# A change to a kernel

A Trainium2 kernel in Tile for eight cores. Each change is traced through the code before it is run; then its result is given, and at the end why.

## The inputs

From the reference program:

~~~python
kernel_name = 'mk_seq_postln_d2_jaxref_r8_a54be9'
~~~

The reference program's inputs, by name, type and shape, before any split over the cores:

~~~text
L0_attn_x: bfloat16 [2, 512, 512]
L0_attn_wq: bfloat16 [512, 4096]
L0_attn_wk: bfloat16 [512, 1024]
L0_attn_wv: bfloat16 [512, 1024]
L0_attn_wo: bfloat16 [4096, 512]
L0_ffn_W_gate: bfloat16 [1376, 512]
L0_ffn_W_up: bfloat16 [1376, 512]
L0_ffn_W_down: bfloat16 [512, 1376]
L1_attn_Wq: bfloat16 [512, 512]
L1_attn_Wk: bfloat16 [512, 128]
L1_attn_Wv: bfloat16 [512, 128]
L1_attn_Wo: bfloat16 [512, 512]
L1_ffn_weight: bfloat16 [512, 512]
L1_ffn_lora_A: bfloat16 [8, 512, 16]
L1_ffn_lora_B: bfloat16 [8, 16, 512]
L1_ffn_gw1: bfloat16 [32, 512]
L1_ffn_gb1: bfloat16 [32]
L1_ffn_ln_gamma: bfloat16 [32]
L1_ffn_ln_beta: bfloat16 [32]
L1_ffn_gw2: bfloat16 [8, 32]
L1_ffn_gb2: bfloat16 [8]
~~~

## The kernel

This version passes the check below. Parts that the changes do not touch are left out, as marked.

~~~python
import contextlib
import math
import ml_dtypes
import numpy as np
import concourse.bass as bass
from concourse import mybir
from concourse.kernels.custom_comms.mesh import (
    tile_mesh_allgather_device,
    tile_mesh_alltoall_device,
)
A = mybir.AluOpType
AF = mybir.ActivationFunctionType
AX = mybir.AxisListType
BF = mybir.dt.bfloat16
F32 = mybir.dt.float32
F16 = mybir.dt.float16
RG = [list(range(8))]
ALL8 = ("core_a", "core_b", "hbm")
NEG = -1.0e30
EPS = 1e-5
DEBUG = None
def input_shard_spec():
    return {
        "L0_attn_wq": (None, ALL8),
        "L0_attn_wk": (None, ALL8),
        "L0_attn_wv": (None, ALL8),
        "L0_ffn_W_gate": ("core_a", ("core_b", "hbm")),
        "L0_ffn_W_up": ("core_a", ("core_b", "hbm")),
        "L0_ffn_W_down": (("core_b", "hbm"), "core_a"),
        "L1_ffn_weight": (ALL8, None),
    }
def _bits(a, half):
    a = a.astype(np.float32)
    return a.astype(np.float16).view(ml_dtypes.bfloat16) if half else a.astype(ml_dtypes.bfloat16)
def _consts():
    parts, off, n = [], {}, 0
    def add(name, a, half=True):
        nonlocal n
        off[name] = (n, n + a.shape[1], half)
        parts.append(_bits(a, half))
        n += a.shape[1]
    p = np.arange(128)
    add("ident", np.eye(128), False)
    add("ident16", np.eye(128))
    r0 = np.zeros((128, 128))
    for d in range(64):
        r0[d + 64, d] = -1.0
        r0[d, d + 64] = 1.0
    add("rot0", r0)
    r1 = np.zeros((128, 128))
    for j in range(4):
        for d in range(8):
            r1[32 * j + d + 8, 32 * j + d] = -1.0
            r1[32 * j + d, 32 * j + d + 8] = 1.0
    add("rot1", r1)
    q, k = p[:, None], p[None, :]
    prev = np.where(k > q, 0.0, NEG)
    own = np.where(k <= q, 0.0, NEG)
    add("mask", np.concatenate([prev, own], 1), False)
    pos = np.arange(512)[None, :]
    inv = 10000.0 ** (-(np.arange(128) % 64) / 64.0)
    add("cos0", np.cos(pos * inv[:, None]))
    add("sin0", np.sin(pos * inv[:, None]))
    pc = np.zeros((128, 1))
    pc[16::32] = -1.0
    add("kcol", np.repeat(pc, 8, 1))
    add("iota8", np.repeat(np.arange(8)[None, :], 128, 0))
    return np.concatenate(parts, 1), off
def _rank_consts():
    out, off = [], {}
    for r in range(8):
        parts, n = [], 0
        def add(name, a, half=True):
            nonlocal n
            off[name] = (n, n + a.shape[1], half)
            parts.append(_bits(a, half))
            n += a.shape[1]
        pos = np.tile(8 * np.arange(64) + r, 2)
        inv = 1.0 / 500000.0 ** (np.arange(0, 16, 2) / 16.0)
        cos = np.zeros((128, 128))
        sin = np.zeros((128, 128))
        for j in range(4):
            for d in range(16):
                cos[32 * j + d] = np.cos(pos * inv[d % 8])
                sin[32 * j + d] = np.sin(pos * inv[d % 8])
        add("cos1", np.repeat(cos, 4, 1))
        add("sin1", np.repeat(sin, 4, 1))
        kk = (8 * np.arange(16)[None, :] + np.arange(8)[:, None]).reshape(-1)
        qq = 8 * np.arange(16) + r
        m1 = np.where(kk[None, :] <= qq[:, None], 0.0, NEG)
        m1 = np.tile(np.repeat(m1, 4, 0), (2, 1))
        add("mask1", np.tile(m1, (1, 2)), False)
        m2 = np.repeat(np.where(kk[:, None] <= qq[None, :], 0.0, NEG), 4, 1)
        add("mask2", np.tile(m2, (1, 4)), False)
        out.append(np.concatenate(parts, 1))
    return np.stack(out), off
def kernel(tc, ins, outs):
    nc = tc.nc
    V, S, G, T = nc.vector, nc.scalar, nc.gpsimd, nc.tensor
# ... lines 100 to 106 left out
    with pool_cm as pool, work_cm as work:
        l0_cm = tc.sbuf_pool(name="l0", bufs=1)
        l0 = l0_cm.__enter__()
        ones = pool.tile([128, 128], BF, name="ones")
        ones4 = pool.tile([128, 512], BF, name="ones4")
        V.memset(ones[:], 1.0)
        G.memset(ones4[:], 1.0)
        pid = nc.sync.partition_id()
        x_sb = l0.tile([128, 8, 512], BF, name="x_sb")
        xv = ins["L0_attn_x"][:, :, :].rearrange("b (n p) d -> p (b n) d", p=128)
        consts = pool.tile([128, cdata.shape[1]], BF, name="consts")
        nid = co["ident16"][1]
        wk = l0.tile([128, 4, 128], BF, name="wk")
        wv = l0.tile([128, 4, 128], BF, name="wv")
        wq = l0.tile([128, 4, 512], BF, name="wq")
# ... lines 122 to 130 left out
        def C(name):
            a, b, half = co[name]
            return consts[:, a:b].bitcast(F16) if half else consts[:, a:b]
        ident = C("ident")
        ident16 = C("ident16")
        wg = l0.tile([128, 2, 6, 128], BF, name="wg")
        wd = l0.tile([128, 6, 128], BF, name="wd")
        w1 = l0.tile([64, 512], BF, name="w1")
        G.memset(wd[:, 5], 0.0)
        for m, nm in enumerate(("L0_ffn_W_gate", "L0_ffn_W_up")):
            src = ins[nm]
            nc.sync.dma_start(out=wg[:, m, 0:5], in_=src[0:640, :].rearrange("(k p) d -> p k d", p=128))
# ... lines 143 to 146 left out
        x_own = pool.tile([128, 512], BF, name="x_own")
# ... lines 148 to 151 left out
        wo = pool.tile([128, 32, 512], BF, name="wo")
# ... lines 153 to 156 left out
        rconst = pool.tile([128, rdata.shape[2]], BF, name="rconst")
        wq1r = pool.tile([128, 4, 512], BF, name="wq1r")
        wk1r = pool.tile([128, 4, 128], BF, name="wk1r")
        wv1 = pool.tile([128, 4, 128], BF, name="wv1")
        wo1 = pool.tile([128, 4, 512], BF, name="wo1")
        lA = pool.tile([128, 4, 8, 16], BF, name="lA")
        lB = pool.tile([128, 512], BF, name="lB")
        gw1 = pool.tile([32, 512], BF, name="gw1")
        gw2 = pool.tile([8, 32], BF, name="gw2")
        gvec = pool.tile([128, 2, 32], BF, name="gvec")
        brow = pool.tile([1, 40], BF, name="brow")
        def RC(name):
            a, b, half = ro[name]
            return rconst[:, a:b].bitcast(F16) if half else rconst[:, a:b]
        def late_loads(after):
            first = nc.sync.dma_start(out=wq1r[:], in_=ins["L1_attn_Wq"][:, :].rearrange("(c p) n -> p c n", p=128))
            tc.add_manual_dep(
# ... lines 174 to 193 left out
        mhalf = pool.tile([128, 1], F32, name="mhalf")
        G.memset(mhalf[:], -0.5)
        wq1 = pool.tile([128, 4, 2, 4, 4, 32], BF, name="wq1")
        wk1 = pool.tile([128, 4, 2, 4, 32], BF, name="wk1")
        G.memset(wq1[:].rearrange("p a b c d e -> p (a b c d e)"), 0.0)
        G.memset(wk1[:].rearrange("p a b c d -> p (a b c d)"), 0.0)
        mpad = pool.tile([128, 2, 4, 128], F16, name="mpad")
        G.memset(mpad[:].rearrange("p a b c -> p (a b c)"), 0.0)
        ksend = pool.tile([128, 2, 128], F16, name="ksend")
        vsend = pool.tile([128, 8, 17], F16, name="vsend")
        G.memset(vsend[:, :, 16], 1.0)
        def mm(o, l, r, start, stop, **kw):
            return T.matmul(o, l, r, start=start, stop=stop, **kw)
        def layernorm(ps, xn):
            st = work.tile([128, 6], F32, tag="ln_st")
            mv = work.tile([128, 2], F32, tag="ln_mv")
            ve = work.tile([128, 1], F32, tag="ln_ve")
            rs = work.tile([128, 1], F32, tag="ln_rs")
            V.bn_stats(st[:], ps)
            V.bn_aggr(mv[:], st[:])
            G.tensor_scalar(ve[:], mv[:, 1:2], EPS, 0.0, A.add, A.add)
            last = G.tensor_tensor(rs[:], ve[:], mhalf[:], A.pow)
            V.tensor_scalar(xn, ps, mv[:, 0:1], rs[:], A.subtract, A.mult)
            return last
        def transpose_x(xn, psT, xT):
            for c in range(4):
                T.transpose(psT[:, c], xn[:, 128 * c:128 * c + 128], ident16)
            V.tensor_copy(xT, psT)
        def emit_out(xn):
            res = l1.tile([128, 8, 512], BF, name="res")
            tile_mesh_allgather_device(tc, res[:], xn, "R p f -> S p R f", replica_groups=RG)
            ov = out[:, :, :].rearrange("b (i r) d -> (b i) r d", r=8)
            nc.sync.dma_start(out=ov[0:64], in_=res[0:64])
            nc.scalar.dma_start(out=ov[64:128], in_=res[64:128])
        xT = l0.tile([128, 4, 1024], BF, name="xT")
        qT = l0.tile([128, 4, 1024], F16, name="qT")
        kT = l0.tile([128, 1024], F16, name="kT")
        Vs = l0.tile([128, 8, 128], F16, name="Vs")
        wsend = l0.tile([128, 2400], BF, name="wsend")
        wall = pool.tile([128, 8, 2400], BF, name="wall")
# ... lines 234 to 236 left out
        gw1T = pool.tile([128, 4, 32], BF, name="gw1T")
        gw2T = pool.tile([32, 8], BF, name="gw2T")
        asend = [l0.tile([128, 8, w], F16, name=f"asend{p}") for p, w in enumerate((256, 128, 128))]
        arecv = [l0.tile([128, 8, w], F16, name=f"arecv{p}") for p, w in enumerate((256, 128, 128))]
        sc0 = 1.0 / math.sqrt(128.0)
        with tc.psum_pool(name="ps0", bufs=1) as pp:
            def tp_tile():
                return pp.tile([128, 512], BF, name="tp", tag="tp", bufs=2)[:]
            def mm_tile():
                return pp.tile([128, 512], F32, name="mm", tag="mm", bufs=2)
            def s_tile():
                return pp.tile([128, 512], F32, name="s", tag="s", bufs=2)
            def warm(k):
                for _ in range(k):
                    mm(wps[:], ones[:], ones4[:], True, True)
            wps = pp.tile([128, 512], F32, name="o", tag="o", bufs=2)
            def x_block(n):
                ps = tp_tile()
                for c in range(4):
                    T.transpose(ps[:, 128 * c:128 * c + 128], x_sb[:, n, 128 * c:128 * c + 128], ident)
                src = ps.rearrange("p (c t) -> p c t", c=4)
                dst = xT[:, :, 128 * n:128 * n + 128]
                if n % 2 == 0:
                    V.tensor_copy(dst, src)
                else:
                    S.copy(dst, src)
            def project(ps, w, hf):
                for c in range(4):
                    mm(ps, w(c), xT[:, c, 512 * hf:512 * hf + 512], c == 0, c == 3)
            def rope(ps, dst, hf, scale, add_engine):
                qs = work.tile([128, 512], F16, tag="qs")
                t1 = work.tile([128, 512], F16, tag="t1")
                t2 = work.tile([128, 512], F16, tag="t2")
                S.activation(qs[:], ps, AF.Copy, scale=scale)
                V.tensor_tensor(t1[:], qs[:], C("cos0"), A.mult)
                def rest():
                    rot = mm_tile()
                    mm(rot[:], C("rot0"), qs[:], True, True)
                    V.tensor_tensor(t2[:], rot[:], C("sin0"), A.mult)
                    add_engine.tensor_tensor(dst, t1[:], t2[:], A.add)
                return rest
            def k_piece(hf):
                ps = s_tile()
                project(ps[:], lambda c: wk[:, c], hf)
                return rope(ps[:], kT[:, 512 * hf:512 * hf + 512], hf, 1.0, V)
            def q_piece(h, hf, first=False):
                ps = s_tile() if first else mm_tile()
                project(ps[:], lambda c: wq[:, c, 128 * h:128 * h + 128], hf)
                return rope(ps[:], qT[:, h, 512 * hf:512 * hf + 512], hf, sc0, V if first else G)
            def v_piece(g):
                ps = s_tile()
                for n in range(4):
                    for c in range(4):
                        b = 4 * g + n
                        mm(ps[:, 128 * n:128 * n + 128], xT[:, c, 128 * b:128 * b + 128], wv[:, c], c == 0, c == 3)
                S.copy(Vs[:, 4 * g:4 * g + 4].rearrange("p a b -> p (a b)"), ps[:])
# ... lines 293 to 318 left out
            def block_lo(m, i):
                return 128 if m % 2 == 0 and i == 0 else 0
            def scores(u):
# ... lines 322 to 324 left out
                negm = work.tile([128, 2], F32, tag="negm", bufs=4)
                sums = work.tile([128, 2], F32, tag="sums", bufs=4)
                rec = work.tile([128, 2], F32, tag="rec", bufs=4)
# ... lines 328 to 330 left out
                ms = work.tile([128, 2, 256], F32, tag="ms", bufs=3)
                P = work.tile([128, 2, 256], F16, tag="P", bufs=3)
                Pn = work.tile([128, 2, 256], F16, tag="Pn", bufs=4)
# ... lines 334 to 348 left out
            def probs_T(u):
# ... lines 350 to 354 left out
                PT = work.tile([128, 512], F16, tag="PT", bufs=3)
# ... lines 356 to 361 left out
            def context(u):
                h, m = units[u]
                PT = state.pop(u)
                o = pp.tile([128, 512], F32, name="o", tag="o", bufs=2)[:, 0:256]
# ... lines 366 to 374 left out
            def out_proj(a, b):
                for k in range(a, b):
                    h, r = divmod(k, 8)
                    at = 128 * h if h < 2 else 0
                    mm(yps[:], arecv[max(h - 1, 0)][:, r, at:at + 128], wo[:, 4 * r + h], False, k == 31)
# ... lines 380 to 399 left out
            for t in range(20):
# ... lines 401 to 409 left out
                if t == 2:
                    tile_mesh_allgather_device(
                        tc, wall[:].rearrange("p r f -> p (r f)").rearrange("p (r f) -> p r f", r=8), wsend[:],
                        "R p f -> S p R f", replica_groups=RG, stream="weights")
                if t == 13:
                    yps = mm_tile()
                    mm(yps[:], ident, x_own[:], True, False)
                with tc.manual_schedule(engines={mybir.EngineType.PE}) if t >= 16 else contextlib.nullcontext():
                    if 3 <= t < 19:
                        probs_T(t - 3)
# ... lines 420 to 423 left out
                if t == 11 or t == 15 or t == 19:
                    g = (t - 11) // 4
                    tile_mesh_alltoall_device(tc, arecv[g][:], asend[g][:], replica_groups=RG, stream=f"heads{g}")
            late_loads(state["mark"])
            out_proj(8, 32)
            x1 = pool.tile([128, 512], F16, name="x1")
            ln1 = layernorm(yps[:], x1[:])
            x1T = pool.tile([128, 4, 128], F16, name="x1T")
            ps = tp_tile()
            transpose_x(x1[:], ps.bitcast(F16).rearrange("p (c t) -> p c t", c=4), x1T[:])
        l0_cm.__exit__(None, None, None)
        l1_cm = tc.sbuf_pool(name="l1", bufs=1, reuse_waits="tile")
        l1 = l1_cm.__enter__()
        if DEBUG == "x1":
            emit_out(x1[:])
            l1_cm.__exit__(None, None, None)
            return
        with tc.psum_pool(name="ps1", bufs=1, reuse_waits="tile") as pp:
            yps = pp.tile([128, 512], F32, tag="y")
            mm(yps[:], ident, x1[:], True, False)
            hT = pool.tile([128, 12, 128], F16, name="hT")
            for g in range(3):
                pg = pp.tile([128, 4, 128], F32, tag="g", bufs=2)
                pu = pp.tile([128, 4, 128], F32, tag="u", bufs=2)
                for m, ps in enumerate((pg, pu)):
                    for q in range(4):
                        fh, k = divmod(4 * g + q, 6)
                        lo = 128 * k if k < 5 else 560
                        for c in range(4):
                            mm(ps[:, q], gu[:, 4 * fh + c, m, lo:lo + 128], x1T[:, c], c == 0, c == 3)
                sg = work.tile([128, 512], F16, tag="sg")
                S.activation(sg[:], pg[:].rearrange("p a b -> p (a b)"), AF.Silu)
                V.tensor_tensor(hT[:, 4 * g:4 * g + 4].rearrange("p a b -> p (a b)"), pu[:].rearrange("p a b -> p (a b)"), sg[:], A.mult)
                for q in range(4):
                    fh, k = divmod(4 * g + q, 6)
                    mm(yps[:], hT[:, 4 * g + q], dT[:, 4 * fh:4 * fh + 4, k, :], False, g == 2 and q == 3)
            x2 = pool.tile([128, 512], F16, name="x2")
            layernorm(yps[:], x2[:])
            x2T = pool.tile([128, 4, 128], F16, name="x2T")
            gps = pp.tile([128, 512], BF, tag="gw")
            for c in range(4):
                T.transpose(gps[:, 32 * c:32 * c + 32], gw1[:, 128 * c:128 * c + 128], ident[0:32, 0:32])
            T.transpose(gps[0:32, 128:136], gw2[:], ident[0:8, 0:8])
            V.tensor_copy(gw1T[:].rearrange("p a b -> p (a b)"), gps[:, 0:128])
            V.tensor_copy(gw2T[:], gps[0:32, 128:136])
            ps = pp.tile([128, 1024], F16, tag="tp")
            transpose_x(x2[:], ps[:, 0:512].rearrange("p (c t) -> p c t", c=4), x2T[:])
        if DEBUG == "x2":
            emit_out(x2[:])
            l1_cm.__exit__(None, None, None)
            return
        with tc.issue_after(ln1.ins):
            for c in range(4):
                for kvh in range(2):
# ... lines 478 to 480 left out
                    )
                G.tensor_copy(wk1[:, c, :, :, 0:16], wk1r[:, c].rearrange("p (v j d) -> p v j d", v=2, j=4))
        kall = l1.tile([128, 8, 256], F16, name="kall")
        vall = l1.tile([128, 8, 136], F16, name="vall")
        kP = l1.tile([128, 2, 8, 128], F16, name="kP")
        q1T = l1.tile([128, 2, 512], F16, name="q1T")
        qaT = l1.tile([128, 2, 512], F16, name="qaT")
        with tc.psum_pool(name="ps2", bufs=1, reuse_waits="tile") as pp:
            kps = pp.tile([128, 256], F32, tag="k")
            for kvh in range(2):
                for c in range(4):
                    mm(kps[:, 128 * kvh:128 * kvh + 128], wk1[:, c, kvh].rearrange("p a b -> p (a b)"), x2T[:, c], c == 0, c == 3)
            vps = pp.tile([128, 128], F32, tag="v")
            for c in range(4):
                mm(vps[:], x2T[:, c], wv1[:, c], c == 0, c == 3)
            V.tensor_copy(vsend[:, :, 0:16], vps[:].rearrange("p (k d) -> p k d", k=8))
            tile_mesh_allgather_device(
                tc, vall[:], vsend[:].rearrange("p k d -> p (k d)"), "R (q i) f -> S (R i) q f",
                sizes={"q": 8, "i": 16}, replica_groups=RG)
            ks = work.tile([128, 256], F16, tag="ks")
            S.copy(ks[:], kps[:])
            kr = pp.tile([128, 256], F32, tag="kr")
            mm(kr[:], C("rot1"), ks[:], True, True)
            t1 = work.tile([128, 256], F16, tag="kt1")
            t2 = work.tile([128, 256], F16, tag="kt2")
            c1 = RC("cos1").rearrange("p (t h) -> p t h", h=4)[:, :, 0]
            s1 = RC("sin1").rearrange("p (t h) -> p t h", h=4)[:, :, 0]
            for kvh in range(2):
                sl = slice(128 * kvh, 128 * kvh + 128)
                V.tensor_tensor(t1[:, sl], ks[:, sl], c1, A.mult)
                V.tensor_tensor(t2[:, sl], kr[:, sl], s1, A.mult)
            V.scalar_tensor_tensor(ksend[:].rearrange("p a b -> p (a b)"), t1[:], C("kcol")[:, 0:1], t2[:], A.add, A.add)
            tile_mesh_allgather_device(
                tc, kall[:], ksend[:].rearrange("p a b -> p (a b)"), "R p f -> S p R f", replica_groups=RG)
            for kvh in range(2):
                qps = pp.tile([128, 512], F32, tag="q", bufs=2)
                qv = qps[:].rearrange("p (t h) -> p h t", h=4)
                for h in range(4):
                    for c in range(4):
                        mm(qv[:, h], wq1[:, c, kvh, h].rearrange("p a b -> p (a b)"), x2T[:, c], c == 0, c == 3)
                qs = work.tile([128, 512], F16, tag="qs")
                S.activation(qs[:], qps[:], AF.Copy, scale=0.25)
                rot = pp.tile([128, 512], F32, tag="rot", bufs=2)
                mm(rot[:], C("rot1"), qs[:], True, True)
                t1 = work.tile([128, 512], F16, tag="t1")
                t2 = work.tile([128, 512], F16, tag="t2")
                V.tensor_tensor(t1[:], qs[:], RC("cos1"), A.mult)
                V.tensor_tensor(t2[:], rot[:], RC("sin1"), A.mult)
                V.tensor_tensor(q1T[:, kvh], t1[:], t2[:], A.add)
            for kvh in range(2):
                V.tensor_copy(
                    kP[:, kvh].rearrange("p q (r i) -> p q r i", r=8),
                    kall[:, :, 128 * kvh:128 * kvh + 128].rearrange("p r (q i) -> p q r i", q=8),
                )
        PT0 = l1.tile([128, 8, 512], F16, name="PT0")
        PT13 = l1.tile([128, 8, 512], F16, name="PT13")
        PT2 = l1.tile([128, 4, 512], F16, name="PT2")
        ctxn = l1.tile([128, 4, 8, 16], F16, name="ctxn")
        ctxT = l1.tile([128, 128, 4], F16, name="ctxT")
        with tc.psum_pool(name="ps3", bufs=1, reuse_waits="tile") as pp:
            def a_tile():
                return pp.tile([128, 2, 512], F32, name="A", tag="A", bufs=2)
            def b_tile():
                return pp.tile([128, 2, 512], F32, name="B", tag="B", bufs=2)
            def pass1(kvh):
                for gs in ((3,), (0, 2), (1,)):
                    for jp in range(2):
                        a = a_tile()
                        segs, o = [], 0
                        for g in gs:
                            segs.append((g, o))
                            o += 128 * (g + 1)
                        for jj in range(2):
                            for x, (g, o) in enumerate(segs):
                                mm(a[:, jj, o + 128 * g:o + 128 * g + 128], ident, RC("mask1")[:, 0:128], x == 0, True, skip_group_check=True)
                        for (g, o) in segs:
                            for jj in range(2):
                                j = 2 * jp + jj
                                for b in range(2):
                                    mm(a[64 * b:64 * b + 64, jj, o:o + 128 * (g + 1)],
                                       q1T[32 * j:32 * j + 32, kvh, 256 * b + 64 * g:256 * b + 64 * g + 64],
                                       kP[32 * j:32 * j + 32, kvh, 4 * b:4 * b + g + 1, :],
                                       False, True, tile_position=(32 * j, 64 * b), skip_group_check=True)
                        for (g, o) in segs:
                            dst = mpad[:, kvh, g].rearrange("p (j d) -> p j d", j=4)[:, 2 * jp:2 * jp + 2, 16:17]
                            V.tensor_reduce(dst, a[:, :, o:o + 128 * (g + 1)], AX.X, A.max)
                mt = a_tile()
                mtb = mt[:, 0].bitcast(F16)[:, 0:512].rearrange("p (b g c) -> p b g c", b=2, g=4)
                for g in range(4):
                    T.transpose(mtb[:, :, g], mpad[:, kvh, g], ident16)
                V.tensor_tensor(qaT[:, kvh], q1T[:, kvh], mt[:, 0].bitcast(F16)[:, 0:512], A.add)
            def sc2(o, kvh, j, b, kb):
                mm(o, kP[32 * j:32 * j + 32, kvh, 4 * b + kb, :],
                   qaT[32 * j:32 * j + 32, kvh, 256 * b + 64 * kb:256 * b + 256],
                   False, True, tile_position=(32 * j, 0), skip_group_check=True)
            def pass2(kvh):
                for jp in range(2):
                    t = b_tile()
                    for jj in range(2):
                        mm(t[:, jj].rearrange("p (b c) -> p b c", b=2)[:, :, 0:64], ident, RC("mask2")[:, 0:128], True, True, skip_group_check=True)
                    for b in range(2):
                        for jj in range(2):
                            sc2(t[:, jj, 256 * b:256 * b + 256], kvh, 2 * jp + jj, b, 0)
                    S.activation(PT0[:, 4 * kvh + 2 * jp:4 * kvh + 2 * jp + 2], t[:], AF.Exp)
                for jp in range(2):
                    t = b_tile()
                    for jj in range(2):
                        mm(t[:, jj, 0:384].rearrange("p (b c) -> p b c", b=2)[:, :, 0:64], ident, RC("mask2")[:, 0:128], True, True, skip_group_check=True)
                        mm(t[:, jj, 384:512], ident, RC("mask2")[:, 0:128], False, True, skip_group_check=True)
                    for b in range(2):
                        for jj in range(2):
                            sc2(t[:, jj, 192 * b:192 * b + 192], kvh, 2 * jp + jj, b, 1)
                            sc2(t[:, jj, 384 + 64 * b:448 + 64 * b], kvh, 2 * jp + jj, b, 3)
                    S.activation(PT13[:, 4 * kvh + 2 * jp:4 * kvh + 2 * jp + 2], t[:], AF.Exp)
            def pass2_kb2():
                for jp in range(2):
                    t = b_tile()
                    for jj in range(2):
                        mm(t[:, jj].rearrange("p (b c) -> p b c", b=4)[:, :, 0:64], ident, RC("mask2"), True, True, skip_group_check=True)
                    for kvh in range(2):
                        for b in range(2):
                            for jj in range(2):
                                o = 256 * kvh + 128 * b
                                sc2(t[:, jj, o:o + 128], kvh, 2 * jp + jj, b, 2)
                    S.activation(PT2[:, 2 * jp:2 * jp + 2], t[:], AF.Exp)
            def pv(kvh):
                t = a_tile()
                o = t[:, 0, 0:272].rearrange("p (j x f) -> p j x f", j=4, x=4)
                first = True
                def one(dst, kv, l, b, kb):
                    nonlocal first
                    mm(dst, l, vall[:, 4 * b + kb, 17 * kv:17 * kv + 17], first, True, skip_group_check=True)
                    first = False
                for j in range(4):
                    kv = 4 * kvh + j
                    for b in range(2):
                        for hf in range(2):
                            one(o[:, j, 2 * b + hf], kv, PT0[:, kv, 256 * b + 128 * hf:256 * b + 128 * hf + 128], b, 0)
                        one(o[:, j, 2 * b + 1], kv, PT13[:, kv, 192 * b + 64:192 * b + 192], b, 1)
                        one(o[:, j, 2 * b + 1], kv, PT2[:, j, 256 * kvh + 128 * b:256 * kvh + 128 * b + 128], b, 2)
                for j in range(4):
                    kv = 4 * kvh + j
                    for b in range(2):
                        one(o[64:128, j, 2 * b], kv, PT13[:, kv, 192 * b:192 * b + 64], b, 1)
                        one(o[64:128, j, 2 * b + 1], kv, PT13[:, kv, 384 + 64 * b:448 + 64 * b], b, 3)
                rec = work.tile([128, 4, 4], F32, tag="rec1")
                V.reciprocal(rec[:], o[:, :, :, 16])
                V.tensor_tensor(
                    ctxn[:, :, 4 * kvh:4 * kvh + 4, :].rearrange("p x j d -> p j x d"), o[:, :, :, 0:16],
                    rec[:].unsqueeze(3).to_broadcast([128, 4, 4, 16]), A.mult)
            pass1(0)
            pass2(0)
            pass1(1)
            pass2(1)
            pass2_kb2()
            pv(0)
            pv(1)
            t = a_tile()
            cps = t[:, 0].bitcast(F16)[:, 0:512]
            for x in range(4):
                T.transpose(cps[:, 128 * x:128 * x + 128], ctxn[:, x].rearrange("p k d -> p (k d)"), ident16)
            V.tensor_copy(ctxT[:].rearrange("p t h -> p (t h)"), cps)
            y = b_tile()
            yps = y[:, 0]
            mm(yps, ident, x2[:], True, False)
            for h in range(4):
                mm(yps, ctxT[:, :, h], wo1[:, h], False, h == 3)
            x3 = pool.tile([128, 512], F16, name="x3")
            layernorm(yps, x3[:])
            x3T = pool.tile([128, 4, 128], F16, name="x3T")
            t = a_tile()
            transpose_x(x3[:], t[:, 0].bitcast(F16)[:, 0:512].rearrange("p (c t) -> p c t", c=4), x3T[:])
        if DEBUG == "x3":
            emit_out(x3[:])
            l1_cm.__exit__(None, None, None)
            return
        with tc.psum_pool(name="ps4", bufs=1, reuse_waits="tile") as pp:
            hp = pp.tile([128, 32], F32, tag="hp")
            mm(hp[:], ones[0:1, :], brow[:, 0:32], True, False)
            for c in range(4):
                mm(hp[:], x3T[:, c], gw1T[:, c], False, c == 3)
            st = work.tile([128, 6], F32, tag="ln_st")
            mv = work.tile([128, 2], F32, tag="ln_mv")
            ve = work.tile([128, 1], F32, tag="ln_ve")
            rs = work.tile([128, 1], F32, tag="ln_rs")
            V.bn_stats(st[:], hp[:])
            V.bn_aggr(mv[:], st[:])
            G.tensor_scalar(ve[:], mv[:, 1:2], EPS, 0.0, A.add, A.add)
            G.tensor_tensor(rs[:], ve[:], mhalf[:], A.pow)
            hn = work.tile([128, 32], F32, tag="hn")
            V.tensor_scalar(hn[:], hp[:], mv[:, 0:1], rs[:], A.subtract, A.mult)
            V.tensor_tensor(hn[:], hn[:], gvec[:, 0], A.mult)
            V.tensor_tensor(hn[:], hn[:], gvec[:, 1], A.add)
            hr = work.tile([128, 32], F16, tag="hr")
            V.tensor_scalar(hr[:], hn[:], 0.0, None, A.max)
            hTp = pp.tile([32, 128], F16, tag="hTp")
            T.transpose(hTp[:], hr[:], ident16)
            hTs = work.tile([32, 128], F16, tag="hTs")
            V.tensor_copy(hTs[:], hTp[:])
            gp = pp.tile([128, 8], F32, tag="gp")
            mm(gp[:], ones[0:1, :], brow[:, 32:40], True, False)
            mm(gp[:], hTs[:], gw2T[:], False, True)
            gs = work.tile([128, 8], F32, tag="gs")
            V.tensor_copy(gs[:], gp[:])
            v8 = work.tile([128, 8], F32, tag="v8")
            i8 = work.tile([128, 8], mybir.dt.uint32, tag="i8")
            i8f = work.tile([128, 2], F32, tag="i8f")
            V.max(v8[:], gs[:])
            V.max_index(i8[:], v8[:], gs[:])
            V.tensor_copy(i8f[:], i8[:, 0:2])
            oh = work.tile([128, 2, 8], BF, tag="oh")
            for k in range(2):
                V.tensor_scalar(oh[:, k], C("iota8"), i8f[:, k:k + 1], None, A.is_equal)
            cp = pp.tile([128, 16], F32, tag="cp")
            mm(cp[:], ones[:], oh[:].rearrange("p a b -> p (a b)"), True, True)
            csend = work.tile([128, 16], F32, tag="csend")
            V.tensor_copy(csend[:], cp[:])
            call = pool.tile([128, 8, 16], F32, name="call")
            tile_mesh_allgather_device(tc, call[:], csend[:], "R p f -> S p R f", replica_groups=RG)
            d12 = work.tile([128, 4], F32, tag="d12")
            V.tensor_tensor(d12[:, 0:1], v8[:, 1:2], v8[:, 0:1], A.subtract)
            S.activation(d12[:, 1:2], d12[:, 0:1], AF.Exp)
            V.tensor_scalar(d12[:, 2:3], d12[:, 1:2], 1.0, None, A.add)
            g2 = work.tile([128, 2], F32, tag="g2")
            V.reciprocal(g2[:, 0:1], d12[:, 2:3])
            V.tensor_tensor(g2[:, 1:2], g2[:, 0:1], d12[:, 1:2], A.mult)
            wgt = work.tile([128, 2, 8], F32, tag="wgt")
            for k in range(2):
                V.tensor_scalar(wgt[:, k], oh[:, k], g2[:, k:k + 1], 1.0 / 16.0, A.mult, A.mult)
            yps = pp.tile([128, 512], F32, tag="y")
            mm(yps[:], ident, x3[:], True, False)
            for c in range(4):
                mm(yps[:], x3T[:, c], wT[:, :, c, :], False, False)
            tmp = pp.tile([128, 128], F32, tag="tmp")
            for c in range(4):
                mm(tmp[:], lA[:, c].rearrange("p e r -> p (e r)"), x3T[:, c], c == 0, c == 3)
            tmps = work.tile([128, 128], F32, tag="tmps")
            S.copy(tmps[:], tmp[:])
            cnt = work.tile([128, 16], F32, tag="cnt")
            V.tensor_reduce(cnt[:], call[:].rearrange("p r f -> p f r"), AX.X, A.add)
            al = work.tile([128, 16], F32, tag="al")
            V.tensor_scalar(al[:], cnt[:], 384.0, None, A.is_le)
            V.tensor_tensor(al[:], al[:], wgt[:].rearrange("p a b -> p (a b)"), A.mult)
            wsum = work.tile([128, 8], F16, tag="wsum")
            V.tensor_tensor(wsum[:], al[:, 0:8], al[:, 8:16], A.add)
            wexp = work.tile([128, 8, 16], F16, tag="wexp")
            V.tensor_copy(wexp[:], wsum[:].unsqueeze(2).to_broadcast([128, 8, 16]))
            wtp = pp.tile([128, 128], F32, tag="wtp")
            mm(wtp[:], wexp[:].rearrange("p e r -> p (e r)"), ident, True, True)
            tw = work.tile([128, 128], F16, tag="tw")
            V.tensor_tensor(tw[:], wtp[:], tmps[:], A.mult)
            mm(yps[:], tw[:], lB[:], False, True)
            x4 = pool.tile([128, 512], BF, name="x4")
            layernorm(yps[:], x4[:])
        emit_out(x4[:])
        l1_cm.__exit__(None, None, None)
~~~

## The check

Each version is built for the chip and then run in the instruction-level simulator with its race detector on. The run must end, and the outputs must be finite and agree with the reference within bounds. A version can fail by a data race, a semaphore race, a deadlock, NaN or inf, wrong values, a read of memory that it has not written, or a refusal by the build. The simulator fills memory that was never written with NaN and refuses most reads of bytes that still belong to an earlier tile. Tile gives a tile its slot at its first write; tiles of one tag take their slots in the order in which the code first writes them, while other ready work may be reordered; a deadlock over slots is found when the kernel is built.

## Change 1, to the kernel above

~~~diff
--- before.py
+++ after.py
@@ -61,9 +61,9 @@
     inv = 10000.0 ** (-(np.arange(128) % 64) / 64.0)
     add("cos0", np.cos(pos * inv[:, None]))
     add("sin0", np.sin(pos * inv[:, None]))
-    pc = np.zeros((128, 1))
-    pc[16::32] = -1.0
-    add("kcol", np.repeat(pc, 8, 1))
+    kneg = np.zeros((128, 128))
+    kneg[0, 16::32] = -1.0
+    add("kneg", kneg)
     add("iota8", np.repeat(np.arange(8)[None, :], 128, 0))
     return np.concatenate(parts, 1), off
 def _rank_consts():
@@ -83,8 +83,11 @@
             for d in range(16):
                 cos[32 * j + d] = np.cos(pos * inv[d % 8])
                 sin[32 * j + d] = np.sin(pos * inv[d % 8])
+            cos[32 * j + 16] = 1.0
         add("cos1", np.repeat(cos, 4, 1))
         add("sin1", np.repeat(sin, 4, 1))
+        add("cosk", np.tile(cos, (1, 2)))
+        add("sink", np.tile(sin, (1, 2)))
         kk = (8 * np.arange(16)[None, :] + np.arange(8)[:, None]).reshape(-1)
         qq = 8 * np.arange(16) + r
         m1 = np.where(kk[None, :] <= qq[:, None], 0.0, NEG)
@@ -109,6 +112,8 @@
         l0 = l0_cm.__enter__()
         ones = pool.tile([128, 128], BF, name="ones")
         ones4 = pool.tile([128, 512], BF, name="ones4")
+        ones16 = pool.tile([1, 128], F16, name="ones16")
+        G.memset(ones16[:], 1.0)
         V.memset(ones[:], 1.0)
         G.memset(ones4[:], 1.0)
         pid = nc.sync.partition_id()
@@ -441,7 +446,7 @@
         with tc.psum_pool(name="ps1", bufs=1, reuse_waits="tile") as pp:
             yps = pp.tile([128, 512], F32, tag="y")
             mm(yps[:], ident, x1[:], True, False)
-            hT = pool.tile([128, 12, 128], F16, name="hT")
+            hT = l1.tile([128, 12, 128], F16, name="hT")
             for g in range(3):
                 pg = pp.tile([128, 4, 128], F32, tag="g", bufs=2)
                 pu = pp.tile([128, 4, 128], F32, tag="u", bufs=2)
@@ -457,9 +462,9 @@
                 for q in range(4):
                     fh, k = divmod(4 * g + q, 6)
                     mm(yps[:], hT[:, 4 * g + q], dT[:, 4 * fh:4 * fh + 4, k, :], False, g == 2 and q == 3)
-            x2 = pool.tile([128, 512], F16, name="x2")
+            x2 = l1.tile([128, 512], F16, name="x2")
             layernorm(yps[:], x2[:])
-            x2T = pool.tile([128, 4, 128], F16, name="x2T")
+            x2T = l1.tile([128, 4, 128], F16, name="x2T")
             gps = pp.tile([128, 512], BF, tag="gw")
             for c in range(4):
                 T.transpose(gps[:, 32 * c:32 * c + 32], gw1[:, 128 * c:128 * c + 128], ident[0:32, 0:32])
@@ -488,30 +493,28 @@
         with tc.psum_pool(name="ps2", bufs=1, reuse_waits="tile") as pp:
             kps = pp.tile([128, 256], F32, tag="k")
             for kvh in range(2):
+                o = kps[:, 128 * kvh:128 * kvh + 128]
+                mm(o, C("kneg")[0:1, :], ones16[0:1, :], True, False)
                 for c in range(4):
-                    mm(kps[:, 128 * kvh:128 * kvh + 128], wk1[:, c, kvh].rearrange("p a b -> p (a b)"), x2T[:, c], c == 0, c == 3)
+                    mm(o, wk1[:, c, kvh].rearrange("p a b -> p (a b)"), x2T[:, c], False, c == 3)
+            ks = work.tile([128, 256], F16, tag="ks")
+            S.copy(ks[:], kps[:])
+            kr = pp.tile([128, 256], F32, tag="kr")
+            mm(kr[:], C("rot1"), ks[:], True, True)
+            t1 = work.tile([128, 256], F16, tag="kt1")
+            t2 = work.tile([128, 256], F16, tag="kt2")
+            V.tensor_tensor(t1[:], ks[:], RC("cosk"), A.mult)
+            V.tensor_tensor(t2[:], kr[:], RC("sink"), A.mult)
+            V.tensor_tensor(ksend[:].rearrange("p a b -> p (a b)"), t1[:], t2[:], A.add)
+            tile_mesh_allgather_device(
+                tc, kall[:], ksend[:].rearrange("p a b -> p (a b)"), "R p f -> S p R f", replica_groups=RG, stream="keys")
             vps = pp.tile([128, 128], F32, tag="v")
             for c in range(4):
                 mm(vps[:], x2T[:, c], wv1[:, c], c == 0, c == 3)
             V.tensor_copy(vsend[:, :, 0:16], vps[:].rearrange("p (k d) -> p k d", k=8))
             tile_mesh_allgather_device(
                 tc, vall[:], vsend[:].rearrange("p k d -> p (k d)"), "R (q i) f -> S (R i) q f",
-                sizes={"q": 8, "i": 16}, replica_groups=RG)
-            ks = work.tile([128, 256], F16, tag="ks")
-            S.copy(ks[:], kps[:])
-            kr = pp.tile([128, 256], F32, tag="kr")
-            mm(kr[:], C("rot1"), ks[:], True, True)
-            t1 = work.tile([128, 256], F16, tag="kt1")
-            t2 = work.tile([128, 256], F16, tag="kt2")
-            c1 = RC("cos1").rearrange("p (t h) -> p t h", h=4)[:, :, 0]
-            s1 = RC("sin1").rearrange("p (t h) -> p t h", h=4)[:, :, 0]
-            for kvh in range(2):
-                sl = slice(128 * kvh, 128 * kvh + 128)
-                V.tensor_tensor(t1[:, sl], ks[:, sl], c1, A.mult)
-                V.tensor_tensor(t2[:, sl], kr[:, sl], s1, A.mult)
-            V.scalar_tensor_tensor(ksend[:].rearrange("p a b -> p (a b)"), t1[:], C("kcol")[:, 0:1], t2[:], A.add, A.add)
-            tile_mesh_allgather_device(
-                tc, kall[:], ksend[:].rearrange("p a b -> p (a b)"), "R p f -> S p R f", replica_groups=RG)
+                sizes={"q": 8, "i": 16}, replica_groups=RG, stream="values")
             for kvh in range(2):
                 qps = pp.tile([128, 512], F32, tag="q", bufs=2)
                 qv = qps[:].rearrange("p (t h) -> p h t", h=4)
@@ -528,7 +531,7 @@
                 V.tensor_tensor(t2[:], rot[:], RC("sin1"), A.mult)
                 V.tensor_tensor(q1T[:, kvh], t1[:], t2[:], A.add)
             for kvh in range(2):
-                V.tensor_copy(
+                (V.tensor_copy, S.copy)[kvh](
                     kP[:, kvh].rearrange("p q (r i) -> p q r i", r=8),
                     kall[:, :, 128 * kvh:128 * kvh + 128].rearrange("p r (q i) -> p q r i", q=8),
                 )
@@ -542,29 +545,28 @@
                 return pp.tile([128, 2, 512], F32, name="A", tag="A", bufs=2)
             def b_tile():
                 return pp.tile([128, 2, 512], F32, name="B", tag="B", bufs=2)
-            def pass1(kvh):
-                for gs in ((3,), (0, 2), (1,)):
-                    for jp in range(2):
-                        a = a_tile()
-                        segs, o = [], 0
-                        for g in gs:
-                            segs.append((g, o))
-                            o += 128 * (g + 1)
+            def max_tile(kvh, gs, jp):
+                a = a_tile()
+                segs, o = [], 0
+                for g in gs:
+                    segs.append((g, o))
+                    o += 128 * (g + 1)
+                for jj in range(2):
+                    for x, (g, o) in enumerate(segs):
+                        mm(a[:, jj, o + 128 * g:o + 128 * g + 128], ident, RC("mask1")[:, 0:128], x == 0, True, skip_group_check=True)
+                for (g, o) in segs:
+                    for b in range(2):
                         for jj in range(2):
-                            for x, (g, o) in enumerate(segs):
-                                mm(a[:, jj, o + 128 * g:o + 128 * g + 128], ident, RC("mask1")[:, 0:128], x == 0, True, skip_group_check=True)
-                        for (g, o) in segs:
-                            for jj in range(2):
-                                j = 2 * jp + jj
-                                for b in range(2):
-                                    mm(a[64 * b:64 * b + 64, jj, o:o + 128 * (g + 1)],
-                                       q1T[32 * j:32 * j + 32, kvh, 256 * b + 64 * g:256 * b + 64 * g + 64],
-                                       kP[32 * j:32 * j + 32, kvh, 4 * b:4 * b + g + 1, :],
-                                       False, True, tile_position=(32 * j, 64 * b), skip_group_check=True)
-                        for (g, o) in segs:
-                            dst = mpad[:, kvh, g].rearrange("p (j d) -> p j d", j=4)[:, 2 * jp:2 * jp + 2, 16:17]
-                            V.tensor_reduce(dst, a[:, :, o:o + 128 * (g + 1)], AX.X, A.max)
-                mt = a_tile()
+                            j = 2 * jp + jj
+                            mm(a[64 * b:64 * b + 64, jj, o:o + 128 * (g + 1)],
+                               q1T[32 * j:32 * j + 32, kvh, 256 * b + 64 * g:256 * b + 64 * g + 64],
+                               kP[32 * j:32 * j + 32, kvh, 4 * b:4 * b + g + 1, :],
+                               False, True, tile_position=(32 * j, 64 * b), skip_group_check=True)
+                for (g, o) in segs:
+                    dst = mpad[:, kvh, g].rearrange("p (j d) -> p j d", j=4)[:, 2 * jp:2 * jp + 2, 16:17]
+                    V.tensor_reduce(dst, a[:, :, o:o + 128 * (g + 1)], AX.X, A.max)
+            def max_T(kvh):
+                mt = b_tile()
                 mtb = mt[:, 0].bitcast(F16)[:, 0:512].rearrange("p (b g c) -> p b g c", b=2, g=4)
                 for g in range(4):
                     T.transpose(mtb[:, :, g], mpad[:, kvh, g], ident16)
@@ -573,17 +575,18 @@
                 mm(o, kP[32 * j:32 * j + 32, kvh, 4 * b + kb, :],
                    qaT[32 * j:32 * j + 32, kvh, 256 * b + 64 * kb:256 * b + 256],
                    False, True, tile_position=(32 * j, 0), skip_group_check=True)
-            def pass2(kvh):
-                for jp in range(2):
-                    t = b_tile()
+            def exp_tile(kvh, i):
+                t = b_tile()
+                if i < 2:
+                    jp = i
                     for jj in range(2):
                         mm(t[:, jj].rearrange("p (b c) -> p b c", b=2)[:, :, 0:64], ident, RC("mask2")[:, 0:128], True, True, skip_group_check=True)
                     for b in range(2):
                         for jj in range(2):
                             sc2(t[:, jj, 256 * b:256 * b + 256], kvh, 2 * jp + jj, b, 0)
                     S.activation(PT0[:, 4 * kvh + 2 * jp:4 * kvh + 2 * jp + 2], t[:], AF.Exp)
-                for jp in range(2):
-                    t = b_tile()
+                elif i < 4:
+                    jp = i - 2
                     for jj in range(2):
                         mm(t[:, jj, 0:384].rearrange("p (b c) -> p b c", b=2)[:, :, 0:64], ident, RC("mask2")[:, 0:128], True, True, skip_group_check=True)
                         mm(t[:, jj, 384:512], ident, RC("mask2")[:, 0:128], False, True, skip_group_check=True)
@@ -592,17 +595,15 @@
                             sc2(t[:, jj, 192 * b:192 * b + 192], kvh, 2 * jp + jj, b, 1)
                             sc2(t[:, jj, 384 + 64 * b:448 + 64 * b], kvh, 2 * jp + jj, b, 3)
                     S.activation(PT13[:, 4 * kvh + 2 * jp:4 * kvh + 2 * jp + 2], t[:], AF.Exp)
-            def pass2_kb2():
-                for jp in range(2):
-                    t = b_tile()
+                else:
+                    for jp in range(2):
+                        mm(t[:, jp].rearrange("p (b c) -> p b c", b=4)[:, :, 0:64], ident, RC("mask2"), True, True, skip_group_check=True)
                     for jj in range(2):
-                        mm(t[:, jj].rearrange("p (b c) -> p b c", b=4)[:, :, 0:64], ident, RC("mask2"), True, True, skip_group_check=True)
-                    for kvh in range(2):
                         for b in range(2):
-                            for jj in range(2):
-                                o = 256 * kvh + 128 * b
-                                sc2(t[:, jj, o:o + 128], kvh, 2 * jp + jj, b, 2)
-                    S.activation(PT2[:, 2 * jp:2 * jp + 2], t[:], AF.Exp)
+                            for jp in range(2):
+                                o = 256 * jj + 128 * b
+                                sc2(t[:, jp, o:o + 128], kvh, 2 * jp + jj, b, 2)
+                    S.activation(PT2[:, 2 * kvh:2 * kvh + 2], t[:], AF.Exp)
             def pv(kvh):
                 t = a_tile()
                 o = t[:, 0, 0:272].rearrange("p (j x f) -> p j x f", j=4, x=4)
@@ -617,7 +618,8 @@
                         for hf in range(2):
                             one(o[:, j, 2 * b + hf], kv, PT0[:, kv, 256 * b + 128 * hf:256 * b + 128 * hf + 128], b, 0)
                         one(o[:, j, 2 * b + 1], kv, PT13[:, kv, 192 * b + 64:192 * b + 192], b, 1)
-                        one(o[:, j, 2 * b + 1], kv, PT2[:, j, 256 * kvh + 128 * b:256 * kvh + 128 * b + 128], b, 2)
+                        at = 256 * (j % 2) + 128 * b
+                        one(o[:, j, 2 * b + 1], kv, PT2[:, 2 * kvh + j // 2, at:at + 128], b, 2)
                 for j in range(4):
                     kv = 4 * kvh + j
                     for b in range(2):
@@ -628,13 +630,22 @@
                 V.tensor_tensor(
                     ctxn[:, :, 4 * kvh:4 * kvh + 4, :].rearrange("p x j d -> p j x d"), o[:, :, :, 0:16],
                     rec[:].unsqueeze(3).to_broadcast([128, 4, 4, 16]), A.mult)
-            pass1(0)
-            pass2(0)
-            pass1(1)
-            pass2(1)
-            pass2_kb2()
-            pv(0)
-            pv(1)
+            parts = [(gs, jp) for gs in ((3,), (0, 2), (1,)) for jp in range(2)]
+            with tc.manual_schedule(engines={mybir.EngineType.PE}):
+                for p in parts:
+                    max_tile(0, *p)
+                max_tile(1, *parts[0])
+                max_T(0)
+                for i in range(5):
+                    max_tile(1, *parts[i + 1])
+                    exp_tile(0, i)
+                max_T(1)
+                exp_tile(1, 0)
+                exp_tile(1, 1)
+                pv(0)
+                for i in range(2, 5):
+                    exp_tile(1, i)
+                pv(1)
             t = a_tile()
             cps = t[:, 0].bitcast(F16)[:, 0:512]
             for x in range(4):
@@ -645,9 +656,9 @@
             mm(yps, ident, x2[:], True, False)
             for h in range(4):
                 mm(yps, ctxT[:, :, h], wo1[:, h], False, h == 3)
-            x3 = pool.tile([128, 512], F16, name="x3")
+            x3 = l1.tile([128, 512], F16, name="x3")
             layernorm(yps, x3[:])
-            x3T = pool.tile([128, 4, 128], F16, name="x3T")
+            x3T = l1.tile([128, 4, 128], F16, name="x3T")
             t = a_tile()
             transpose_x(x3[:], t[:, 0].bitcast(F16)[:, 0:512].rearrange("p (c t) -> p c t", c=4), x3T[:])
         if DEBUG == "x3":
@@ -695,7 +706,7 @@
             mm(cp[:], ones[:], oh[:].rearrange("p a b -> p (a b)"), True, True)
             csend = work.tile([128, 16], F32, tag="csend")
             V.tensor_copy(csend[:], cp[:])
-            call = pool.tile([128, 8, 16], F32, name="call")
+            call = l1.tile([128, 8, 16], F32, name="call")
             tile_mesh_allgather_device(tc, call[:], csend[:], "R p f -> S p R f", replica_groups=RG)
             d12 = work.tile([128, 4], F32, tag="d12")
             V.tensor_tensor(d12[:, 0:1], v8[:, 1:2], v8[:, 0:1], A.subtract)
@@ -730,7 +741,7 @@
             tw = work.tile([128, 128], F16, tag="tw")
             V.tensor_tensor(tw[:], wtp[:], tmps[:], A.mult)
             mm(yps[:], tw[:], lB[:], False, True)
-            x4 = pool.tile([128, 512], BF, name="x4")
+            x4 = l1.tile([128, 512], BF, name="x4")
             layernorm(yps[:], x4[:])
         emit_out(x4[:])
         l1_cm.__exit__(None, None, None)
~~~

### Trace

1. Hunks in order.
 - Constants: `kcol` (8 columns) becomes `kneg` (128 columns, row 0 only). `cos` gets 1.0 at rows 32j+16. New `cosk`, `sink` (256 columns each).
 - New `ones16` [1,128] F16, memset on G.
 - `hT`, `x2`, `x2T`, `x3`, `x3T`, `call`, `x4` move from `pool` to `l1`.
 - ps2: a K=1 matmul seeds `kps`; the key path moves ahead of the value path; the gathers get streams "keys" and "values".
 - The `kP` copy for kvh=1 goes to ScalarE.
 - `max_tile`: loop order becomes b, then jj. `max_T`: uses a B tile.
 - `exp_tile`: five cases; the kb=2 case is now per kvh, and `PT2` is laid out anew. `pv` reads `PT2` at new indices.
 - Main sequence under `manual_schedule` on PE.

2. Constants and the -1 row. `mm(o, C("kneg")[0:1, :], ones16[0:1, :], True, False)` has K=1, F16 on both sides, output [128,128]: partition m gets kneg[0,m], so rows 16, 48, 80, 112 hold -1. `wk1` is memset to zero and written only at `0:16`, so later matmuls add 0 there. `rot1` has no nonzero column at 32j+16, so `kr` is 0 there; `cosk` is 1 and `sink` 0, giving `ksend` = -1, the value `kcol` supplied before. The kvh=1 start clears the bits of the whole bank, but the kvh=0 group is complete by then and its data stays. This closes.

3. Does cos row 16 = 1 also disturb queries? `cos1` is multiplied by `qs`, whose row 32j+16 comes from the `wq1` columns 16 and above. The memset clears them; the copy itself is partly left out (lines 478-480). `wq1r` has 512 columns for 2*4*4 = 32 heads, so 16 per head, which fits 0:16. On that width row 16 stays 0.

4. Shapes. `np.tile(cos, (1, 2))` is 128x256, matching `t1` [128,256]; column 128*kvh+t holds cos[t], the same value as the removed `c1`. Offsets come from `ro`, so later masks shift with the tile width. The loads of `rconst` are left out.

5. Space. `pool` loses 3072+1024+1024+1024+1024+512+1024 = 8704 bytes and gains 1024+240+256 = 1520. `l1` held 8192+4096+2176+4096+2048+2048+8192+8192+4096+1024+1024 = 45184, now 53888. Even the printed `l0` tiles alone exceed that: x_sb, xT and qT 24576, asend and arecv 16384, wsend 4800, wq 4096, wg 3072, wk and wv 2048, kT and Vs 4096, wd 1536, w1 1024, total 61632. No space problem arises. `l1` is opened before `hT` with `reuse_waits="tile"`, and closed after `emit_out`, so the moved tiles live long enough.

6. Streams. Are `kall` and `vall` both written before use? Each gather's destination is distinct, and `kP` reads `kall` while `pv` reads `vall`, both through tiles. The streams remove ordering between two independent gathers. `ksend` is fully written by `V.tensor_tensor` before its gather; `vsend` column 16 was memset earlier. How the library implements streams is not printed; nothing visible here conflicts.

7. `S.copy` for `kP[:, 1]`: SBUF to SBUF, partition plus three free dims, F16. ScalarE may read and write SBUF. The two copies write disjoint halves.

8. `max_tile` banks. `a` is [128,2,512] F32, so jj picks a bank. For jp=0: (b0,jj0) row tile 0 in bank 0; (b0,jj1) row tile 32 in bank 1; (b1,jj0) row tile 0 in bank 0; (b1,jj1) row tile 32 in bank 1. With jp=1 the row tiles are 64 and 96, on another tile. Each bank therefore sees just one row tile after the mask matmuls, which span all rows. The new order interleaves banks without mixing row tiles in a bank.

9. `exp_tile` with i<4. `sc2(t[:, jj, ...], kvh, 2 * jp + jj, ...)`: bank jj, row tile 32(2jp+jj). For i=0 bank 0 gets row 0 and bank 1 row 32; for i=3 bank 0 gets row 64 and bank 1 row 96. Again one row tile per bank.

10. `exp_tile` with i=4. The call is `sc2(t[:, jp, o:o + 128], kvh, 2 * jp + jj, b, 2)`, with jj outermost, then b, then jp. Bank is now jp and row tile is 32(2jp+jj):
 - jj0 b0: row 0 to bank 0 columns 0:128; row 64 to bank 1.
 - jj0 b1: row 0 to bank 0 columns 128:256; row 64 to bank 1.
 - jj1 b0: row 32 to bank 0 columns 256:384; row 96 to bank 1.
 - jj1 b1: row 32 to bank 0 columns 384:512; row 96 to bank 1.
 So bank 0 is written from row tiles 0 and 32, and bank 1 from 64 and 96. The removed `pass2_kb2` wrote `t[:, jj, ...]` with jp fixed per tile, hence one row tile per bank.

11. Can these two writes overlap? Take (jj0,b1,jp0): row 0, bank 0. Next is (jj0,b1,jp1): row 64, bank 1. Then (jj1,b0,jp0): row 32, bank 0. The three occupy different row groups. The Trainium skill's TensorE page states that matmuls on different row groups run concurrently, starting about 4 ns apart; each streams 128 columns, about 53 ns warm. The third starts while the first still writes. Completion in program order does not separate them. Both output all 128 partitions, so they share every quadrant; disjoint columns do not help, since the PSUM page states that two TensorE writes from different row tiles of one tiling mode into one bank and quadrant raise a collision and that software must order them.

12. Does anything order them? Both are PE instructions on one queue, so Tile gives them queue order only, which does not cover different row tiles in one bank. `manual_schedule` fixes the PE issue order and thereby makes this adjacency certain; it adds no wait. Between them sits only the bank 1 matmul, and no full-array matmul. The suspicion stands, for kvh=0 and kvh=1 alike.

13. Values otherwise. `PT2[:, 2*kvh+jp, 256*jj+128*b]` is written; `pv` reads `2*kvh + j//2` and `256*(j%2)+128*b` with j = 2jp+jj. These agree. The mask `t[:, jp]` lands at columns 0, 128, 256, 384, the first 64 of each block, as the diagonal requires.

14. Slots. A and B have two slots each. Six A tiles of kvh 0, then one of kvh 1, are released by V reductions that need only matmuls already issued. `max_T(0)` takes a B slot, released by the `qaT` add; each exp frees its B slot on ScalarE. `pv(0)` comes after all five `exp_tile(0, i)`, and its A slot is freed by V. `pv(1)` follows `exp_tile(1, 4)`. PE never waits on a later PE instruction, so no cycle appears.

15. Weighing. Masks, key constant, `PT2` indices, space and slots hold on the printed lines. The kb=2 tile mixes row tiles 0 and 32 in bank 0, and 64 and 96 in bank 1, with nothing ordering the writes and with the PE order fixed. This is met at `exp_tile(0, 4)`, on every schedule. The forecast is a PSUM bank conflict, reported as a data race.

Verdict before the run: it fails with a data race (chance of passing: 12 in 100).

### Result

The version failed with a data race.

~~~text
concourse.bass_interp.WorkerRaceCondition: Worker process crashed during simulation: 1 (exit code 1), 2 (exit code 1), 3 (exit code 1), 4 (exit code 1), 5 (exit code 1), 6 (exit code 1), 7 (exit code 1), 8 (exit code 1)
Worker 1 raised bass_rust.PsumBankConflict: PSUM bank conflict (core 0): PE WRITE(B_1471) and the earlier PE WRITE(B_1471) both use PSUM bank 6, partitions 0-31, and nothing orders them: the earlier instruction is PE instruction #1272 and engine PE is only synchronized with PE instructions through #1214. PSUM collision: two Tensor Engine matmuls from different row tiles (stationary operands at SBUF partitions 0 and 32, tiling mode 32x128) write the same PSUM bank quadrant (partitions 0-127 and 0-127) without ordering. The PE array runs different row tiles of one tiling mode concurrently; on tr [cut]
Prior Instruction I-1476 :  PE Matmult out=[dt.float32@B_1471_set+128:[[1024, 128], [1, 128]]] in=[dt.float16@qaT_1188_set+384:[[1024, 32], [1, 128]], dt.float16@kP_1186_set+768:[[2048, 32], [1, 128]]] start_tensor_calc=False stop_tensor_calc=True tile_size=(32, 128) tile_position=(0, 0) ldweights=False  layer=timed_kernel
Current Instruction I-1478 :  PE Matmult out=[dt.float32@B_1471_set+256:[[1024, 128], [1, 128]]] in=[dt.float16@qaT_1188_set+32896:[[1024, 32], [1, 128]], dt.float16@kP_1186_set+65792:[[2048, 32], [1, 128]]] start_tensor_calc=False stop_tensor_calc=True tile_size=(32, 128) tile_position=(32, 0) ldweights=False  layer=timed_kernel
Prior Instruction Traceback:
File "kernel.py", line 641, in kernel
exp_tile(0, i)
File "kernel.py", line 605, in exp_tile
sc2(t[:, jp, o:o + 128], kvh, 2 * jp + jj, b, 2)
File "kernel.py", line 575, in sc2
mm(o, kP[32 * j:32 * j + 32, kvh, 4 * b + kb, :],
~~~

## Trying a fix

Steps 10 to 12 found this fault. In `B_1471`, bank 6, I-1476 writes column 128 from row tile 0 and I-1478 column 256 from row tile 32, unordered. Four row tiles cannot share two banks. A repair has to give each its own bank, for both kvh.

~~~diff
--- before.py
+++ after.py
@@ -598,11 +598,12 @@
                 else:
                     for jp in range(2):
-                        mm(t[:, jp].rearrange("p (b c) -> p b c", b=4)[:, :, 0:64], ident, RC("mask2"), True, True, skip_group_check=True)
-                    for jj in range(2):
+                        if jp == 1:
+                            t = b_tile()
+                        for jj in range(2):
+                            mm(t[:, jj, 0:256].rearrange("p (b c) -> p b c", b=2)[:, :, 0:64], ident, RC("mask2")[:, 0:128], True, True, skip_group_check=True)
                         for b in range(2):
-                            for jp in range(2):
-                                o = 256 * jj + 128 * b
-                                sc2(t[:, jp, o:o + 128], kvh, 2 * jp + jj, b, 2)
-                    S.activation(PT2[:, 2 * kvh:2 * kvh + 2], t[:], AF.Exp)
+                            for jj in range(2):
+                                sc2(t[:, jj, 128 * b:128 * b + 128], kvh, 2 * jp + jj, b, 2)
+                        S.activation(PT2[:, 2 * kvh + jp].rearrange("p (j c) -> p j c", j=2), t[:, :, 0:256], AF.Exp)
             def pv(kvh):
                 t = a_tile()
~~~

Each B tile now takes one `jp`, so bank `jj` sees only row tile 32(2jp+jj). Reuse of a slot waits for the exp that read both banks. `PT2` keeps its layout, so `pv` is unchanged, and the masks still cover 64 columns at 0 and 128. The new risk is one more B tile per kvh in the fixed PE order; its slot needs only earlier exps, so no cycle arises. A fault hidden behind the conflict is the larger doubt. Chance of passing: 84 in 100.

The patched version passed the check.

The run confirms that the conflict is gone. The patch cures the fault, though the patched version was not run on a chip. It gives up the single exp over a full kb=2 tile: each kvh now takes two B tiles, half of each bank used, and two exps. "Four row tiles cannot share two banks" is too strong: they can where a wait orders the writes. For the same reason a repair need not give each row tile its own bank.

## Why change 1 failed

The deciding rule is in the message and on the Trainium skill's PSUM page: two row tiles of one tiling mode may not write one bank and quadrant at the same time, and software must order them. The removed `pass2_kb2` picked the bank by `jj` with `jp` fixed per tile, which protected these lines. The hazard is real on a chip too: the page measures error 1004 at four or more fp32 columns per matmul.

The trace in hindsight. Steps 10 to 12 decided it, and they hold. Step 4 is wrong in one detail: at rows 32j+16 `cosk` holds 1, while the removed `c1` held 0 there. That difference is intended, as step 2 explains, and has no part in the fault.

Step 4 rested on the left-out `rconst` loads, step 3 partly on the left-out lines of the `wq1` copy, and step 6 on stream handling that is not printed. The patched version keeps the key seed, the streams, the ScalarE `kP` copy and the `l1` tiles, so those doubts are settled for the check, though no run tested any of them alone.

To carry over. When matmuls with `tile_position` are regrouped over PSUM banks, list for each bank the row tiles that write it; two different row tiles of one tiling mode in one bank and quadrant need an ordering beyond PE queue order, even at disjoint columns.
